# A change to a kernel

A Trainium2 kernel in raw Bass for eight cores. Each change is traced through the code before it is run; then its result is given, and at the end why.

## The inputs

From the reference program:

~~~python
kernel_name = 'mk_adaln_d1_jaxref_2048_6e315a'
~~~

The reference program's inputs, by name, type and shape, before any split over the cores:

~~~text
L0_attn_x: float32 [8, 2048, 2048]
L0_attn_Wq: float32 [2048, 2048]
L0_attn_Wk: float32 [2048, 2048]
L0_attn_Wv: float32 [2048, 2048]
L0_attn_Wo: float32 [2048, 2048]
L0_ffn_router_weight: float32 [8, 2048]
L0_ffn_gate_up_proj: float32 [8, 2816, 2048]
L0_ffn_down_proj: float32 [8, 2048, 1408]
L0_ffn_sh_gate_w: float32 [5632, 2048]
L0_ffn_sh_up_w: float32 [5632, 2048]
L0_ffn_sh_down_w: float32 [2048, 5632]
L0_ffn_shared_gate_w: float32 [1, 2048]
L0_c: float32 [8, 2048]
L0_wmod: float32 [2048, 12288]
~~~

## The kernel

This version passes the check below. Parts that the changes do not touch are left out, as marked.

~~~python
import contextlib
import numpy as np
import concourse.bass as bass
import concourse.mybir as mybir
from concourse.bass_utils import run_bass_kernel_spmd
F32 = mybir.dt.float32
F16 = mybir.dt.float16
I32 = mybir.dt.int32
I8 = mybir.dt.int8
AF = mybir.ActivationFunctionType
ALU = mybir.AluOpType
AX = mybir.AxisListType.X
KC = 16
S = 2048
D = 2048
# ... lines 16 to 22 left out
RING_ATT = 5
RING_FFN = 7
# ... lines 25 to 33 left out
MODC = {0: "sa", 1: "ca", 2: "ga", 3: "sb", 4: "cb", 5: "gb"}
MODF = (1, 2, 4, 5, 7, 8, 10, 11)
COLOF = {"sa": 0, "ca": 16, "sb": 32, "cb": 48}
SEMS = (
    "cons_in", "c_in", "cf_in", "smask_in", "rtsg_in", "siluc_ok", "silucb_ok",
    "group_done", "w_used", "mrow_ok", "modcol_ok", "gate_ok",
    "ln_stat", "ln_aggr", "rs_ok", "ln_rec", "xn_ok", "t1_ok", "hsc_ok",
    "k_ok", "kv_ok", "scan_ok", "vhat_ok", "wog_ok", "x1_ok", "t2_ok",
    "route", "sig_ok", "e2_ok", "gidx_ok",
    "sil_ok", "hid_ok", "ts_ok", "ssil_ok", "shid_ok", "y_ok", "yd_ok", "dw_in",
    "r_ok", "rsum_ok", "gated_ok", "base_ok", "ftmp_ok", "fin_ok", "eps_ok",
    "vv_ok", "mod_used",
)
def gate_or_up(q, n):
    return ("G", q, n // 2, "gu"[n % 2], (0, 1, 2, 3))
def program():
# ... lines 50 to 65 stand in the diff
    for t in range(4):
        p += [("WO", t, (0, 1))]
    for t in range(4):
        p += [("WO", t, (2, 3)), ("LN", 16 + t)]
    for t in range(4, 16):
        if t % 2 == 0:
            p += [("T2", t // 2 - 2)]
        p += [("WO", t, (0, 1, 2, 3)), ("LN", 16 + t)]
    p += [("T2", 6)]
    p += [("FFN",)]
    order = [0, 12, 1, 8, 2, 13, 3, 9, 4, 14, 5, 10, 6, 11, 7]
    first = order[0]
# ... lines 78 to 106 left out
    for q in range(NQ - 1):
        if q:
            shared += [gate_or_up(q, n) for n in range(2 * IM)]
        shared += [("D", q, pn, part) for pn in range(4) for part in range(4)]
# ... lines 111 to 117 left out
    p += [("D", 3, pn, part) for pn in range(4) for part in range(4)]
# ... lines 119 to 123 left out
    for st in prog:
# ... lines 125 to 142 left out
def cover(steps):
    out = list(steps)
    for st in steps:
        if st[0] == "SG" and st[2] == 0:
            i = out.index(st)
# ... lines 148 to 154 left out
def spread(a, cost, b, time):
    suma, sumb = sum(map(cost, a)), sum(map(time, b))
    out, ia, done, at = [], 0, 0.0, 0.0
    for x in b:
        while ia < len(a) and done * sumb <= at * suma:
            done += cost(a[ia])
# ... lines 161 to 167 left out
class Plan:
    def __init__(self, prog):
        self.g, self.freed, self.load, self.used, self.source = {}, [], {}, [], []
        self.place, self.turn, self.before = [], [], []
        self.last_in, self.ring, self.next = {}, RING_ATT, 0
        self.count = {}
        self.y = {}
        self.sd_order = []
        self.wused = 0
        self.slotno, self.tileno = {}, {}
        for st in prog:
            kind = st[0]
            if kind == "MOD":
# ... lines 181 to 189 stand in the diff
                        self.weights(("mod", fs, kk), ("WMOD", fs, kk), "group_done", self.last)
            elif kind == "COL":
                self.group(("col", st[1]), "modcol_ok")
            elif kind == "T1":
                for b in range(4):
                    self.group(("t1", st[1], b), "t1_ok")
            elif kind == "QKV":
                f, c = st[1:]
                for w, sem in (("k", "k_ok"), ("v", "kv_ok"), ("q", "vhat_ok")):
                    self.group((w, f, c), sem)
                    if c == 0:
                        self.weights((w, f), ("QKV", f, "kvq".index(w)), "group_done", 0)
                    if c == 3:
                        self.used[self.load[w, f]] = ("group_done", self.last)
            elif kind == "WO":
                for pn in st[2]:
                    self.group(("wo", st[1], pn), "x1_ok")
            elif kind == "T2":
                for b in range(4):
                    self.group(("t2", st[1], b), "t2_ok", 4)
            elif kind == "RT":
                self.group("rt", "route")
# ... lines 212 to 217 left out
            elif kind == "TK":
                self.group("tk", "gidx_ok")
            elif kind == "G":
                q, i, w, cs = st[1:]
                for c in cs:
                    self.group((w, q, i, c), "sil_ok" if w == "g" else "hid_ok")
# ... lines 224 to 228 left out
            elif kind == "TS":
# ... lines 230 to 233 left out
                for b in range(2):
                    self.group(("ts", s, t, b), "ts_ok", 8)
            elif kind == "SG":
                s, i = st[1:]
                for w, sem in (("sg", "ssil_ok"), ("su", "shid_ok")):
                    self.group((w, s, i), sem)
                    self.weights((w, s, i), ("GU", s, 2 * i + (w == "su")), "group_done", self.last)
            elif kind == "SD":
                s, pn = st[1:]
                for t in range(SIZES[s]):
                    self.y["sd", s, pn, t] = len(self.y)
                    self.group(("sd", s, pn, t), "y_ok")
                for kg in range(3):
                    self.weights(("sd", s, pn, kg), ("DN", s, pn, kg), "group_done", self.last)
            elif kind == "D":
                q, pn, part = st[1:]
                for t in range(4 * part, 4 * part + 4):
                    if q < 3:
                        self.y["d", q, pn, t] = len(self.y)
                    self.group(("d", q, pn, t), ("y_ok", "yd_ok", "yd_ok", "ftmp_ok")[q])
    def group(self, key, sem, by=1):
        self.count[sem] = self.count.get(sem, 0) + by
        self.g[key] = len(self.freed)
        self.freed.append((sem, self.count[sem]))
        self.last = len(self.freed)
# ... lines 259 to 278 left out
def _build():
# ... lines 280 to 286 left out
    def dram(name, shape, dtype, kind="ExternalInput"):
        return nc.dram_tensor(name, shape, dtype, kind=kind).ap()
    X = dram("X", [S, D], F32)
# ... lines 290 to 311 left out
    rb = [sbuf("rb0", [128, 32768], I8), sbuf("rb1", [128, 32768], I8)]
    s1 = sbuf("s1", [128, 4096], I8)
    wring = sbuf("wring", [128, RING_FFN * 4096], I8)
    late = wring[:, RING_ATT * 4096:RING_FFN * 4096]
    gab = sbuf("gab", [128, 4096], I8)
    gb16 = sbuf("gb16", [128, 2048], F16)
    def carve(region, off, dtype, *shape):
        n = int(np.prod(shape)) * (2 if dtype == F16 else 4)
        ap = region[:, off:off + n].bitcast(dtype)
        if len(shape) == 2:
            ap = ap.rearrange("p (a b) -> p a b", b=shape[-1])
# ... lines 323 to 330 stand in the diff
    kst = [carve(ra, 100352 + 1024 * i, F16, 512) for i in range(2)]
    kv = [carve(late, 2048 * i, F32, 512) for i in range(2)]
    kvt = [carve(late, 4096 + 2048 * i, F32, 512) for i in range(2)]
    mring = [carve(ra, 65536 + 4096 * i, F16, 2, 1024) for i in range(8)]
    vh = [carve(rb[i], 0, F16, KC, 1024) for i in range(2)]
    wo_t = [carve(ra, 65536, F16, KC, 512), carve(ra, 81920, F16, KC, 512),
            carve(ra, 0, F16, KC, 512), carve(ra, 16384, F16, KC, 512)]
    x1t = [carve(ra, 32768 + 8192 * i, F32, 2048) for i in range(4)]
    xn2 = [carve(late, 0, F16, 2048), carve(late, 4096, F16, 2048),
           carve(ra, 98304, F16, 2048), carve(s1, 0, F16, 2048)]
    ga16 = carve(gab, 0, F16, 2048)
    h2 = vh
    hid = carve(ra, 0, F16, IM, 2048)
    xg = carve(ra, 45056, F16, KC, 512)
# ... lines 345 to 394 left out
    ident, ones1, tri = cons[:, 0:128], cons[:, 128:256], cons[:, 256:384]
# ... lines 396 to 400 left out
    modv = sbuf("modv", [128, 64], F32)
    stats = sbuf("stats", [128, 24], F32)
    mv = sbuf("mv", [128, 2], F32)
    rs = sbuf("rs", [128, 1], F32)
    rr = sbuf("rr", [128, 1], F32)
    eps = sbuf("eps", [128, 1], F32)
    ps = [stack.enter_context(nc.psum_tensor(f"ps{i}", [128, 512], F32)).ap()
          for i in range(NBANK)]
    sem = {n: stack.enter_context(nc.semaphore(n)) for n in SEMS}
    def sems(name, n):
        return [stack.enter_context(nc.semaphore(f"{name}{i}")) for i in range(n)]
# ... lines 412 to 418 stand in the diff
    stag_in = sems("stag_in", 2)
    yst_sent = sems("yst_sent", NYST)
    dr_in = sems("dr_in", 2)
    prev_in = sems("prev_in", NPREV)
    yg_in = sems("yg_in", 2)
    sht_in = sems("sht_in", 2)
    x1h_in = sems("x1h_in", 2)
    base_sent = sems("base_sent", 2)
    fb_in = sems("fb_in", NFB)
    fb_sent = sems("fb_sent", NFB)
    def bank(key):
        return ps[pl.g[key] % NBANK]
    def bank16(key):
        return bank(key).bitcast(F16)
    def done(key):
        return pl.g[key] + 1
# ... lines 435 to 441 left out
    LAST_QKV = done(("q", 15, 3))
    LAST_WO = done(("wo", 15, 3))
    LAST_SD = done(("sd", order[-1], 3, SIZES[order[-1]] - 1))
    LAST_TS = done(("ts", order[-1], SIZES[order[-1]] - 1, 1))
    N_Y = len(pl.y)
    def ysent(y):
        return yst_sent[y % NYST], 16 * (y // NYST + 1)
    def pe_program():
        pe = nc.tensor
        def wait_bank(key):
            g = pl.g[key]
            if g >= NBANK:
                name, value = pl.freed[g - NBANK]
                pe.wait_ge(sem[name], value)
        def wait_load(key):
# ... lines 457 to 472 stand in the diff
                    pe.wait_ge(mod_in[kk], 16 * (fs - 3))
                    w = mring[kk]
                for j in range(2):
                    k = 2 * kk + j
                    lhs = siluc[:, k:k + 1] if row else silucb[:, k, :]
                    ma = pe.matmul(a, lhs, w[:, j, 0:512], start=(k == 0), stop=(k == KC - 1))
# ... lines 479 to 492 stand in the diff
            for b in range(4):
                wait_bank(("t1", p, b))
                for kk in range(4):
                    for j in range(2):
# ... lines 497 to 511 stand in the diff
                m.then_inc(sem["group_done"], 1)
        def wo(t, pns):
            v, c0 = vtile(t)
            pe.wait_ge(sem["vhat_ok"], 64)
            for pn in pns:
                pe.wait_ge(wo_in[pn], 64)
                wait_bank(("wo", t, pn))
                for k in range(KC):
                    m = pe.matmul(bank(("wo", t, pn)), v[:, k, c0:c0 + 128], wo_t[pn][:, k, :],
                                  start=(k == 0), stop=(k == KC - 1))
                m.then_inc(sem["group_done"], 1)
        def t2(p):
            pe.wait_ge(sem["xn_ok"], 16 + 2 * p + 2)
            for b in range(4):
                wait_bank(("t2", p, b))
                for kk in range(4):
                    for j in range(2):
                        k = 4 * b + kk
                        m = pe.transpose(
                            bank16(("t2", p, b))[:, kk * 256 + j * 128:kk * 256 + (j + 1) * 128],
                            xn2[(2 * p + j) % 4][:, k * 128:(k + 1) * 128], ident)
                m.then_inc(sem["group_done"], 1)
        def router():
# ... lines 535 to 537 left out
            for t in range(NT):
                v, c0 = vtile(t)
                for k in range(KC):
                    m = pe.matmul(bank("rt")[:, t * 16:t * 16 + 9], v[:, k, c0:c0 + 128],
                                  rtsg[:, k * 9:(k + 1) * 9], start=(k == 0),
                                  stop=(k == KC - 1))
            m.then_inc(sem["group_done"], 1)
        def prefix():
# ... lines 546 to 548 left out
            pe.matmul(bank("pfx")[:, 0:128], tri, flat, start=True, stop=True)
            pe.matmul(bank("pfx")[:, 128:256], ones1, flat, start=True,
                      stop=True).then_inc(sem["group_done"], 1)
        def tokens():
            wait_bank("tk")
            pe.wait_ge(sem["route"], R_TOK)
            for j in range(2 * NT):
                m = pe.matmul(bank("tk")[:, 0:NROWT], ohl[:, j, :], ohh[:, j, :],
                              start=(j == 0), stop=(j == 2 * NT - 1))
            m.then_inc(sem["group_done"], 1)
        def gate_up(q, i, w, cs):
            n = wait_load((w, q, i))
            for c in cs:
# ... lines 562 to 565 left out
                for k in range(KC):
                    m = pe.matmul(bank((w, q, i, c)), slot3(n, KC, 128)[:, k, :],
                                  v[:, k, (c % 2) * 512:(c % 2 + 1) * 512],
                                  start=(k == 0), stop=(k == KC - 1))
                m.then_inc(sem["group_done"], 1)
        def slot_tr(s, t):
            m = pl.tileno[s, t]
            pe.wait_ge(stag_in[m % 2], 16 * (m // 2 + 1))
            for b in range(2):
                wait_bank(("ts", s, t, b))
                for kk in range(8):
                    k = 8 * b + kk
                    x = pe.transpose(bank16(("ts", s, t, b))[:, kk * 128:(kk + 1) * 128],
                                     stag[m % 2][:, k * 128:(k + 1) * 128], ident)
                x.then_inc(sem["group_done"], 1)
        def slot_gate_up(s, i):
            wd = SIZES[s] * 128
            pe.wait_ge(sem["ts_ok"], KC * (pl.tileno[s, SIZES[s] - 1] + 1))
            for w in ("sg", "su"):
                n = wait_load((w, s, i))
                wait_bank((w, s, i))
                for k in range(KC):
                    m = pe.matmul(bank((w, s, i))[:, 0:wd], slot3(n, KC, 128)[:, k, :],
                                  xg[:, k, 0:wd], start=(k == 0), stop=(k == KC - 1))
                m.then_inc(sem["group_done"], 1)
        def slot_down(s, pn):
            pe.wait_ge(sem["shid_ok"], IM * (pl.slotno[s] + 1))
            n = [wait_load(("sd", s, pn, kg)) for kg in range(3)]
            for t in range(SIZES[s]):
                wait_bank(("sd", s, pn, t))
                for k in range(IM):
                    m = pe.matmul(bank(("sd", s, pn, t)), hids[:, k, t * 128:(t + 1) * 128],
                                  slot(n[k // 4])[:, (k % 4) * 512:(k % 4 + 1) * 512],
                                  start=(k == 0), stop=(k == IM - 1))
                m.then_inc(sem["group_done"], 1)
        def shared_down(q, pn, part):
            pe.wait_ge(sem["hid_ok"], 4 * IM * (q + 1))
            if (q, pn) in RING_PANELS:
                w = dr[pn - 1]
                pe.wait_ge(dr_in[pn - 1], 48)
            else:
                w = dw
                pe.wait_ge(sem["dw_in"], 48 * (4 * q + pn + 1 - (2 if (q, pn) == (3, 3) else 0)))
            for t in range(4 * part, 4 * part + 4):
                wait_bank(("d", q, pn, t))
                for k in range(IM):
                    m = pe.matmul(bank(("d", q, pn, t)), hid[:, k, t * 128:(t + 1) * 128],
                                  w[:, k, :], start=(k == 0), stop=(k == IM - 1))
# ... lines 614 to 620 stand in the diff
        for st in prog:
            kind, a = st[0], st[1:]
            if kind == "MOD":
                mod(*a)
            elif kind == "COL":
                col(*a)
            elif kind == "T1":
                t1(*a)
            elif kind == "QKV":
                qkv(*a)
            elif kind == "WO":
# ... lines 632 to 642 left out
            elif kind == "TS":
                slot_tr(*a)
            elif kind == "SG":
                slot_gate_up(*a)
            elif kind == "SD":
                slot_down(*a)
            elif kind == "D":
                shared_down(*a)
    def act_program():
        act = nc.scalar
        nrow = [0]
# ... lines 654 to 661 stand in the diff
            nrow[0] += 1
            for h in range(2):
# ... lines 664 to 669 stand in the diff
                act.copy(h1[:, 4 * b:4 * b + 4, p * 256:(p + 1) * 256],
                         bank16(("t1", p, b)).rearrange("p (k c) -> p k c", c=256)).then_inc(
                             sem["t1_ok"], 1)
        def qkv(f, c):
            n = f * 4 + c
            act.wait_ge(sem["group_done"], done(("k", f, c)))
            if n >= 2:
                act.wait_ge(sem["kv_ok"], n - 1)
            act.copy(kst[n % 2], bank(("k", f, c))).then_inc(sem["k_ok"], 1)
        def t2(p):
            v, c0 = vh[p // 4], (p % 4) * 256
            act.wait_ge(sem["modcol_ok"], 8)
            for k in range(KC):
                b = k // 4
                if k % 4 == 0:
                    act.wait_ge(sem["group_done"], done(("t2", p, b)))
                act.activation(v[:, k, c0:c0 + 256],
                               bank16(("t2", p, b))[:, (k % 4) * 256:(k % 4 + 1) * 256],
                               AF.Identity,
                               bias=modv[:, COLOF["sb"] + k:COLOF["sb"] + k + 1],
                               scale=modv[:, COLOF["cb"] + k:COLOF["cb"] + k + 1]).then_inc(
# ... lines 691 to 696 left out
        def gate(q, i, cs):
            for c in cs:
                n = (q * IM + i) * 4 + c
                act.wait_ge(sem["group_done"], done(("g", q, i, c)))
                if n >= 4:
                    act.wait_ge(sem["hid_ok"], n - 3)
                act.activation(sgt[c], bank(("g", q, i, c)), AF.Silu).then_inc(sem["sil_ok"], 1)
        def slot_gate_up(s, i):
            n = pl.slotno[s] * IM + i
            wd = SIZES[s] * 128
            act.wait_ge(sem["group_done"], done(("sg", s, i)))
            if n >= 2:
                act.wait_ge(sem["shid_ok"], n - 1)
            act.activation(ssgt[n % 2][:, 0:wd], bank(("sg", s, i))[:, 0:wd],
# ... lines 711 to 714 left out
        def slot_down(s, pn):
            for t in range(SIZES[s]):
                y = pl.y["sd", s, pn, t]
                act.wait_ge(sem["group_done"], done(("sd", s, pn, t)))
                wait_yst(y)
                act.copy(yst[y % NYST], bank(("sd", s, pn, t))).then_inc(sem["y_ok"], 1)
        def shared_down(pn, part):
            for t in range(4 * part, 4 * part + 4):
                y = pl.y["d", 0, pn, t]
                act.wait_ge(sem["group_done"], done(("d", 0, pn, t)))
                wait_yst(y)
                act.activation(yst[y % NYST], bank(("d", 0, pn, t)), AF.Copy,
                               scale=sig[:, t:t + 1]).then_inc(sem["y_ok"], 1)
        act.wait_ge(sem["c_in"], 16)
        act.activation(siluc, craw, AF.Silu).then_inc(sem["siluc_ok"], 1)
        act.wait_ge(sem["eps_ok"], 1)
        for st in prog:
            kind, a = st[0], st[1:]
# ... lines 733 to 739 stand in the diff
                qkv(*a)
            elif kind == "T2":
                t2(*a)
            elif kind == "R" and a[0] == "top":
                top()
            elif kind == "G" and a[2] == "g":
                gate(a[0], a[1], a[3])
            elif kind == "SG":
                slot_gate_up(*a)
            elif kind == "SD":
                slot_down(*a)
            elif kind == "D" and a[0] == 0:
                shared_down(a[1], a[2])
    def dve_program():
        dve = nc.vector
        rn = [0]
# ... lines 756 to 764 stand in the diff
                dve.wait_ge(sem["ln_aggr"], t)
            for j in range(4):
                m = dve.bn_stats(stats[:, 6 * j:6 * j + 6], src[:, 512 * j:512 * (j + 1)])
            m.then_inc(sem["ln_stat"], 1)
            dve.wait_ge(sem["ln_stat"], t + 1)
            if t:
                dve.wait_ge(sem["xn_ok"], t)
            dve.bn_aggr(mv, stats).then_inc(sem["ln_aggr"], 1)
            dve.wait_ge(sem["rs_ok"], t + 1)
# ... lines 774 to 782 stand in the diff
                    dve.wait_ge(sem["group_done"], done(("t2", n // 2 - 2, 3)))
                    dve.wait_ge(h2n_sent[n % 4], 16 * (n // 4))
            dve.tensor_scalar(dst, src, mv[:, 0:1], rr, op0=ALU.subtract,
                              op1=ALU.mult).then_inc(sem["xn_ok"], 1)
        def mod(fs):
            if MODC[fs // 2] in COLOF:
                return
            dst = ga16 if MODC[fs // 2] == "ga" else gb16
            for h in range(2):
                o = (fs % 2) * 1024 + h * 512
                g = dst[:, o:o + 512]
                b = bank(("mod", fs, h))
                dve.wait_ge(sem["group_done"], done(("mod", fs, h)))
                dve.tensor_scalar(g, b, 0.0, 2.0, op0=ALU.is_ge, op1=ALU.mult).then_inc(
                    sem["gate_ok"], 1)
                dve.wait_ge(sem["gate_ok"], gates[0] + 1)
                dve.scalar_tensor_tensor(b, g, -1.0, b, op0=ALU.add, op1=ALU.mult).then_inc(
                    sem["gate_ok"], 1)
                dve.wait_ge(sem["gate_ok"], gates[0] + 2)
                dve.tensor_single_scalar(b, b, 0.25, ALU.max).then_inc(sem["gate_ok"], 1)
                dve.wait_ge(sem["gate_ok"], gates[0] + 3)
# ... lines 804 to 822 stand in the diff
            n = f * 4 + c
            dve.wait_ge(sem["k_ok"], n + 1)
            dve.wait_ge(sem["group_done"], done(("v", f, c)))
            if n >= 2:
                dve.wait_ge(sem["scan_ok"], n - 1)
            dve.tensor_mul(kv[n % 2], kst[n % 2], bank(("v", f, c))).then_inc(sem["kv_ok"], 1)
            dve.wait_ge(sem["kv_ok"], n + 1)
            if n >= 2:
                dve.wait_ge(sem["vhat_ok"], n - 1)
            if n:
                dve.wait_ge(sem["scan_ok"], n)
            start = kvt[(n - 1) % 2][:, 511:512] if c else 0.0
            dve.tensor_tensor_scan(kvt[n % 2], kv[n % 2],
                                   ones1[:, 0:1].broadcast_to([128, 512]), start,
                                   op0=ALU.add, op1=ALU.mult).then_inc(sem["scan_ok"], 1)
            dve.wait_ge(sem["scan_ok"], n + 1)
            dve.wait_ge(sem["group_done"], done(("q", f, c)))
            dve.scalar_tensor_tensor(vh[c // 2][:, f, (c % 2) * 512:(c % 2 + 1) * 512],
                                     bank(("q", f, c)), DENOM, kvt[n % 2], op0=ALU.mult,
                                     op1=ALU.mult).then_inc(sem["vhat_ok"], 1)
        def wo(t, pns):
            for pn in pns:
                cols = slice(pn * 512, (pn + 1) * 512)
                b = bank(("wo", t, pn))
                dve.wait_ge(sem["gate_ok"], 16)
                dve.wait_ge(sem["group_done"], done(("wo", t, pn)))
# ... lines 849 to 852 left out
                dve.tensor_tensor(x1t[t % 4][:, cols], b, x1t[t % 4][:, cols],
                                  op=ALU.add).then_inc(sem["x1_ok"], 1)
# ... lines 855 to 863 left out
        def top():
            lr = lgt[:, :, 0:8]
            m1, m2, mx, dd, e2, tmp = v16
            dve.wait_ge(sem["group_done"], done("rt"))
            dve.wait_ge(sem["group_done"], done(("t2", 7, 3)))
            for i in range(4):
                dve.wait_ge(h2n_sent[i], 64)
            seq(dve.tensor_copy(lgt, bank("rt")[:, 0:256].rearrange(
# ... lines 872 to 877 left out
            seq(dve.scalar_tensor_tensor(rL2, rM1, -1e30, lr, op0=ALU.mult, op1=ALU.add))
# ... lines 879 to 884 left out
            seq(dve.tensor_tensor(rMh, rM1, rM2, op=ALU.add))
            dve.wait_ge(sem["e2_ok"], 1)
            seq(dve.tensor_single_scalar(tmp, e2, 1.0, ALU.add))
            seq(dve.reciprocal(w1, tmp))
            seq(dve.tensor_mul(w2, e2, w1))
        def rank():
            dve.wait_ge(sem["group_done"], done("pfx"))
            b = bank("pfx")
# ... lines 893 to 895 left out
            seq(dve.tensor_tensor_scan(rP.rearrange("p a b -> p (a b)"), smask,
                                       rT.rearrange("p a b -> p (a b)"), 0.0,
                                       op0=ALU.mult, op1=ALU.add))
# ... lines 899 to 901 left out
            seq(dve.tensor_tensor(rC, b[:, 0:128].rearrange("p (t e) -> p t e", e=8), rC,
                                  op=ALU.add))
            seq(dve.tensor_copy(rpos, rC))
            seq(dve.tensor_single_scalar(v8i, n8, 127.0, ALU.add))
# ... lines 906 to 911 left out
        def greedy(s):
# ... lines 913 to 920 left out
            seq(dve.scalar_tensor_tensor(mx, v1[1], -1000.0, mx, op0=ALU.mult, op1=ALU.add))
            seq(dve.scalar_tensor_tensor(dl, vv, base, oh, op0=ALU.add, op1=ALU.mult))
            seq(dve.tensor_tensor(rG, rC, wide8(taken), op=ALU.is_ge))
            seq(dve.tensor_mul(rG, rG, wide8(dl)))
            seq(dve.tensor_tensor(rpos, rpos, rG, op=ALU.add))
            seq(dve.scalar_tensor_tensor(taken, oh, z, taken, op0=ALU.mult, op1=ALU.add))
            seq(dve.scalar_tensor_tensor(rem, oh, -z, rem, op0=ALU.mult, op1=ALU.add))
            dve.scalar_tensor_tensor(oh, oh, z, dl, op0=ALU.mult, op1=ALU.add).then_inc(
# ... lines 929 to 933 left out
        def pos():
# ... lines 935 to 957 left out
            seq(dve.tensor_scalar(exs, exs, -1.0, 8.0, op0=ALU.mult, op1=ALU.add))
            def ids(dst, n, base):
                e = exs.unsqueeze(2).broadcast_to([128, NSL, n])
                b = base.unsqueeze(1).broadcast_to([128, NSL, n])
                seq(dve.scalar_tensor_tensor(dst, e, 128.0 * n, b, op0=ALU.mult, op1=ALU.add))
# ... lines 963 to 965 left out
        def slot_tokens():
            dve.wait_ge(sem["group_done"], done("tk"))
            dve.tensor_copy(gidx, bank("tk")[:, 0:NROWT]).then_inc(sem["gidx_ok"], 1)
        def gated_up(q, i, cs):
            if q == 0 and i == 8:
                for j in range(4):
                    dve.wait_ge(x1_sent[j], 64)
            for c in cs:
                n = (q * IM + i) * 4 + c
                dve.wait_ge(sem["sil_ok"], n + 1)
                dve.wait_ge(sem["group_done"], done(("u", q, i, c)))
# ... lines 977 to 982 stand in the diff
                dve.tensor_scalar(xg[:, k, t * 128:(t + 1) * 128],
                                  bank16(("ts", s, t, k // 8))[:, (k % 8) * 128:(k % 8 + 1) * 128],
                                  modv[:, COLOF["cb"] + k:COLOF["cb"] + k + 1],
                                  modv[:, COLOF["sb"] + k:COLOF["sb"] + k + 1],
                                  op0=ALU.mult, op1=ALU.add).then_inc(sem["ts_ok"], 1)
        def slot_gate_up(s, i):
            n = pl.slotno[s] * IM + i
            wd = SIZES[s] * 128
            dve.wait_ge(sem["ssil_ok"], n + 1)
            dve.wait_ge(sem["group_done"], done(("su", s, i)))
            dve.tensor_mul(hids[:, i, 0:wd], ssgt[n % 2][:, 0:wd],
                           bank(("su", s, i))[:, 0:wd]).then_inc(sem["shid_ok"], 1)
        def shared_more(q, pn, part):
            for t in range(4 * part, 4 * part + 4):
                y = pl.y["d", q, pn, t]
                n = ((q - 1) * 4 + pn) * NT + t
                dve.wait_ge(sem["group_done"], done(("d", q, pn, t)))
                dve.wait_ge(prev_in[n % NPREV], 16 * (n // NPREV + 1))
                dve.wait_ge(*ysent(y - NYST))
                dve.scalar_tensor_tensor(yst[y % NYST], bank(("d", q, pn, t)), sig[:, t:t + 1],
                                         prev[n % NPREV], op0=ALU.mult, op1=ALU.add).then_inc(
                                             sem["yd_ok"], 1)
        def base(t):
# ... lines 1006 to 1009 left out
            dve.scalar_tensor_tensor(yb[t % 2], yb[t % 2], w2[:, t:t + 1], ya[t % 2],
                                     op0=ALU.mult, op1=ALU.add).then_inc(sem["r_ok"], 1)
            dve.wait_ge(sem["r_ok"], 2 * t + 2)
            dve.wait_ge(sht_in[t % 2], 16 * (t // 2 + 1))
            dve.tensor_tensor(sht[t % 2], sht[t % 2], yb[t % 2], op=ALU.add).then_inc(
                sem["rsum_ok"], 1)
            dve.wait_ge(sem["rsum_ok"], t + 1)
            for h in range(2):
# ... lines 1018 to 1025 left out
                dve.tensor_tensor(x1h[n % 2], x1h[n % 2], gated, op=ALU.add).then_inc(
                    sem["base_ok"], 1)
        def finish(pn, part):
            if pn == 0 and part == 0:
                for i in range(2):
                    dve.wait_ge(base_sent[i], 16 * NT)
            for t in range(4 * part, 4 * part + 4):
# ... lines 1033 to 1035 left out
                dve.wait_ge(sem["group_done"], done(("d", 3, pn, t)))
                dve.scalar_tensor_tensor(ftmp[e % 2], bank(("d", 3, pn, t)), sig[:, t:t + 1],
# ... lines 1038 to 1040 left out
                dve.wait_ge(sem["ftmp_ok"], e + 1)
                dve.tensor_tensor(fbuf[e % NFB], ftmp[e % 2], fbuf[e % NFB],
                                  op=ALU.add).then_inc(sem["fin_ok"], 1)
        x1_no = {}
        dve.memset(eps, EPS).then_inc(sem["eps_ok"], 1)
        dve.wait_ge(sem["siluc_ok"], 1)
        dve.tensor_copy(silucb, siluc.unsqueeze(2).broadcast_to([128, KC, 128])).then_inc(
            sem["silucb_ok"], 1)
        dve.wait_ge(sem["cons_in"], 16)
        dve.wait_ge(sem["cf_in"], 16)
        for st in prog:
            kind, a = st[0], st[1:]
# ... lines 1053 to 1063 stand in the diff
                wo(*a)
            elif kind == "R":
                {"top": top, "rank": rank, "slot": greedy, "pos": pos}[a[0]](*a[1:])
            elif kind == "G" and a[2] == "u":
                gated_up(a[0], a[1], a[3])
            elif kind == "TK":
                slot_tokens()
            elif kind == "TS":
                slot_tr(*a)
            elif kind == "SG":
                slot_gate_up(*a)
            elif kind == "B":
# ... lines 1076 to 1080 left out
    def pool_program():
# ... lines 1082 to 1084 left out
        def load(key):
# ... lines 1086 to 1089 left out
            elif pl.place[n] == RING_ATT:
                gp.wait_ge(sem["group_done"], done(("t2", 7, 3)))
# ... lines 1092 to 1094 left out
            src = pl.source[n]
            what = src[0]
            dst = slot(n)
            into = slot_in[pl.place[n]]
            if what == "WMOD":
                gp.dma_start(dst, WMOD[src[1], src[2]]).then_inc(into, 16)
            elif what == "QKV":
                gp.dma_start(dst, WQKV[src[1], src[2]]).then_inc(into, 16)
            elif what == "SHGU":
                gp.dma_start(dst, SHGU[src[1]]).then_inc(into, 16)
            elif what == "GU":
                s, j = src[1:]
                gp.indirect_dma_start(dst, None, GUP, column(idg[:, s, j:j + 1]),
# ... lines 1108 to 1110 left out
            elif src[3] < 2:
                s, pn, kg = src[1:]
                gp.indirect_dma_start(dst, None, DWA,
# ... lines 1114 to 1116 left out
            else:
                s, pn, kg = src[1:]
                gp.indirect_dma_start(dst[:, 0:1536], None, DWB,
# ... lines 1120 to 1122 left out
        def mod_load(fs, kk):
            if fs > 4 and kk < 7:
                gp.wait_ge(sem["mod_used"], 7 * (fs - 5) + kk + 1)
            elif fs > 4:
                gp.wait_ge(sem["group_done"], done(("mod", fs - 1, 1)))
            gp.dma_start(mring[kk], WMOD[fs, kk].rearrange(
                "p (j c) -> p j c", c=1024)).then_inc(mod_in[kk], 16)
        def wo_load(n):
            pn, kg = n // 4, n % 4
            if n == 0:
                gp.wait_ge(sem["group_done"], done(("mod", 11, 1)))
            if n == 8:
                gp.wait_ge(sem["group_done"], LAST_QKV)
            gp.dma_start(wo_t[pn][:, 4 * kg:4 * kg + 4, :],
                         WO[n].rearrange("p (k c) -> p k c", c=512)).then_inc(wo_in[pn], 16)
        def gather(s, t):
# ... lines 1139 to 1145 left out
            if m >= 2:
                gp.wait_ge(sem["group_done"], done(("ts", *tiles[m - 2], 1)))
            gp.indirect_dma_start(stag[m % 2], None, H2N, column(gidx[:, row:row + 1])).then_inc(
                stag_in[m % 2], 16)
        def down_load(q, pn):
            if (q, pn) in RING_PANELS:
                dst, into = dr[pn - 1], dr_in[pn - 1]
                gp.wait_ge(sem["group_done"], done(("u", 3, IM - 1, 3)))
            else:
                dst, into = dw, sem["dw_in"]
                if (q, pn) == (3, 3):
                    gp.wait_ge(sem["group_done"], done(("d", 3, 0, NT - 1)))
                elif q or pn:
                    gp.wait_ge(sem["group_done"], done(("d", q - (pn == 0), (pn - 1) % 4, NT - 1)))
            for k0, k1 in ((0, 4), (4, 8), (8, IM)):
                gp.dma_start(dst[:, k0:k1, :], SHD[q, pn][:, k0:k1, :]).then_inc(into, 16)
        def y_gather(t):
            if t == 0:
                gp.wait_ge(sem["group_done"], LAST_SD)
                for y in range(N_Y - NYST, N_Y):
                    gp.wait_ge(*ysent(y))
            if t >= 2:
                gp.wait_ge(sem["rsum_ok"], t - 1)
            gp.indirect_dma_start(ya[t % 2], None, Y, column(posi[:, 0, t:t + 1])).then_inc(
                yg_in[t % 2], 16)
            gp.indirect_dma_start(yb[t % 2], None, Y, column(posi[:, 1, t:t + 1])).then_inc(
                yg_in[t % 2], 16)
        tiles = [e for e, _ in sorted(pl.tileno.items(), key=lambda x: x[1])]
        gup_end = gp.to_reg(NE * 22 * 128 - 1)
        dwa_end = gp.to_reg(NE * 8 * 128 - 1)
        dwb_end = gp.to_reg(NE * 4 * 128 - 1)
# ... lines 1177 to 1183 stand in the diff
                        mod_load(a[0], kk)
            elif kind == "QKV":
                if a[1] == 0:
                    for w in "kvq":
                        load((w, a[0]))
            elif kind == "WOLD":
                wo_load(*a)
            elif kind == "G":
                if 0 in a[3]:
                    load((a[2], a[0], a[1]))
            elif kind == "GA":
                gather(*a)
            elif kind == "SG":
                load(("sg", *a))
                load(("su", *a))
            elif kind == "SD":
                for kg in range(3):
                    load(("sd", *a, kg))
            elif kind == "DL":
                down_load(*a)
            elif kind == "B":
                y_gather(*a)
# ... lines 1206 to 1214 stand in the diff
                sp.wait_ge(sem["xn_ok"], 16 + t - 3)
            sp.dma_start(x1t[t % 4], X[t * 128:(t + 1) * 128, :]).then_inc(xr_in[t % 4], 16)
        def ln2_out(t):
            sp.wait_ge(sem["x1_ok"], 8 + 2 * (t + 1) if t < 4 else 16 + 4 * (t - 3))
            sp.dma_start(X1[t * 128:(t + 1) * 128, :], x1t[t % 4]).then_inc(x1_sent[t % 4], 16)
            sp.wait_ge(sem["xn_ok"], 16 + t + 1)
            sp.dma_start(H2N[t * 128:(t + 1) * 128, :], xn2[t % 4]).then_inc(h2n_sent[t % 4], 16)
            if t + 4 < 16:
                x_again(t + 4)
        ny = {"y_ok": 0, "yd_ok": 0}
        def y_store(y, dst, name):
            ny[name] += 1
            sp.wait_ge(sem[name], ny[name])
            sp.dma_start(dst, yst[y % NYST]).then_inc(yst_sent[y % NYST], 16)
        def prev_load(q, pn, t):
            n = ((q - 1) * 4 + pn) * NT + t
            if n == 0:
                sp.wait_ge(sem["t2_ok"], 128)
                sp.wait_ge(h2n_sent[3], 64)
            if n >= NPREV:
                sp.wait_ge(sem["yd_ok"], n - NPREV + 1)
            sp.wait_ge(*ysent(pl.y["d", q - 1, pn, t]))
            sp.dma_start(prev[n % NPREV],
                         SH[t * 128:(t + 1) * 128, pn * 512:(pn + 1) * 512]).then_inc(
                             prev_in[n % NPREV], 16)
        def x1_half(n):
            t, h = n // 2, n % 2
            if n >= 2:
                sp.wait_ge(base_sent[n % 2], 16 * (n // 2))
            sp.dma_start(x1h[n % 2], X1[t * 128:(t + 1) * 128,
                                        h * 1024:(h + 1) * 1024]).then_inc(x1h_in[n % 2], 16)
        def sh_load(t):
            if t >= 2:
                sp.wait_ge(sem["gated_ok"], 2 * t - 2)
            sp.dma_start(sht[t % 2], SH[t * 128:(t + 1) * 128, :]).then_inc(sht_in[t % 2], 16)
        def base(t):
            if t == 0:
                sp.wait_ge(sem["group_done"], LAST_SD)
                for y in range(N_Y - NYST, N_Y):
                    sp.wait_ge(*ysent(y))
# ... lines 1255 to 1259 left out
            for n in (2 * t, 2 * t + 1):
                h = n % 2
                sp.wait_ge(sem["base_ok"], n + 1)
                sp.dma_start(X1[t * 128:(t + 1) * 128, h * 1024:(h + 1) * 1024],
# ... lines 1264 to 1267 left out
        def f_load(e):
            t, pn = fin[e]
            if e == 0:
                for i in range(2):
                    sp.wait_ge(base_sent[i], 16 * NT)
            if e >= NFB:
                sp.wait_ge(fb_sent[e % NFB], 16 * (e // NFB))
            sp.dma_start(fbuf[e % NFB],
                         X1[t * 128:(t + 1) * 128, pn * 512:(pn + 1) * 512]).then_inc(
                             fb_in[e % NFB], 16)
        def f_store(e):
            t, pn = fin[e]
            sp.wait_ge(sem["fin_ok"], e + 1)
            sp.dma_start(OUT[t * 128:(t + 1) * 128, pn * 512:(pn + 1) * 512],
                         fbuf[e % NFB]).then_inc(fb_sent[e % NFB], 16)
        sp.dma_start(craw, CC).then_inc(sem["c_in"], 16)
        sp.dma_start(cons, CONSTS).then_inc(sem["cons_in"], 16)
        sp.dma_start(cf, CF).then_inc(sem["cf_in"], 16)
        for t in range(16):
            x_load(t)
        sp.wait_ge(sem["group_done"], LAST_QKV)
        for t in range(4):
            x_again(t)
        for st in prog:
# ... lines 1292 to 1294 left out
            elif kind == "RT":
                sp.wait_ge(sem["group_done"], done(("t2", 7, 3)))
                sp.dma_start(smask, SMASK).then_inc(sem["smask_in"], 16)
                sp.dma_start(iota, IOTA).then_inc(sem["smask_in"], 16)
# ... lines 1299 to 1304 left out
            elif kind == "D" and a[0] < 3:
                q, pn, part = a
                tiles = range(4 * part, 4 * part + 4)
# ... lines 1308 to 1323 left out
        for i in range(NFB):
            sp.wait_ge(fb_sent[i], 16 * len(range(i, len(fin), NFB)))
# ... lines 1326 to 1337 left out
def _prep_inputs(ins):
# ... lines 1339 to 1384 left out
    for b in range(8):
        m = dict(shared)
        m["X"] = np.ascontiguousarray(x[b])
# ... lines 1388 to 1396 left out
~~~

## The check

Each version is built for the chip and then run in the instruction-level simulator with its race detector on. The run must end, and the outputs must be finite and agree with the reference within bounds. A version can fail by a data race, a semaphore race, a deadlock, NaN or inf, wrong values, a read of memory that it has not written, or a refusal by the build. The simulator fills memory that was never written with NaN and refuses most reads of bytes that still belong to an earlier tile.

## Change 1, to the kernel above

~~~diff
--- before.py
+++ after.py
@@ -50,16 +50,18 @@
     p = []
     for q in range(8):
         p += [("LN", 2 * q), ("LN", 2 * q + 1), ("T1", q)]
+        p += [("MOD", q // 2, q % 2 * 4, q % 2 * 4 + 4)]
         if q % 2 == 1:
-            p += [("MOD", q // 2), ("COL", q // 2)]
-    p += [("HSC",)]
-    for f in range(16):
+            p += [("COL", q // 2)]
+    p += [("HSC", 0), ("HSC", 1), ("QKV", 0, 0), ("HSC", 2), ("QKV", 0, 1), ("HSC", 3),
+          ("QKV", 0, 2), ("QKV", 0, 3)]
+    for f in range(1, 16):
         for c in range(4):
             p += [("QKV", f, c)]
             if c == 0 and f - 1 in MODF and MODC[(4 + MODF.index(f - 1)) // 2] in COLOF:
                 p += [("COL", 4 + MODF.index(f - 1))]
         if f in MODF:
-            p += [("MOD", 4 + MODF.index(f))]
+            p += [("MOD", 4 + MODF.index(f), 0, 8)]
         if f >= 12:
             p += [("WOLD", 2 * (f - 12)), ("WOLD", 2 * (f - 12) + 1)]
     p += [("WOLD", n) for n in range(8, 16)]
@@ -181,9 +183,10 @@
                 fs = st[1]
                 sem = "mrow_ok" if MODC[fs // 2] in COLOF else "gate_ok"
                 by = 1 if sem == "mrow_ok" else 4
-                self.group(("mod", fs, 0), sem, by)
-                self.group(("mod", fs, 1), sem, by)
-                for kk in range(8 if fs < 4 else 0):
+                if st[3] == 8:
+                    self.group(("mod", fs, 0), sem, by)
+                    self.group(("mod", fs, 1), sem, by)
+                for kk in range(*st[2:]) if fs < 4 else ():
                     if kk < 7:
                         self.weights(("mod", fs, kk), ("WMOD", fs, kk), *self.use())
                     else:
@@ -323,8 +326,9 @@
         if len(shape) == 3:
             ap = ap.rearrange("p (a b c) -> p a b c", b=shape[1], c=shape[2])
         return ap
-    xt = [carve(rb[0], 8192 * i, F32, 2048) for i in range(4)]
-    xn = [carve(late, 4096 * i, F16, 2048) for i in range(2)]
+    xt = ([carve(rb[0], 8192 * i, F32, 2048) for i in range(4)]
+          + [carve(rb[1], 8192 * i, F32, 2048) for i in range(2)])
+    xn = [carve(rb[1], 16384 + 4096 * i, F16, 2048) for i in range(4)]
     silucb = carve(s1, 0, F16, KC, 128)
     mrow = carve(ra, 98304, F16, 1024)
     h1 = carve(ra, 0, F16, KC, 2048)
@@ -412,7 +416,7 @@
     mod_in = sems("mod_in", 8)
     slot_in = sems("slot_in", RING_FFN)
     wo_in = sems("wo_in", 4)
-    xt_in = sems("xt_in", 4)
+    xt_in = sems("xt_in", 6)
     xr_in = sems("xr_in", 4)
     x1_sent = sems("x1_sent", 4)
     h2n_sent = sems("h2n_sent", 4)
@@ -457,16 +461,17 @@
             n = pl.load[key]
             pe.wait_ge(slot_in[pl.place[n]], 16 * pl.turn[n])
             return n
-        def mod(fs):
+        def mod(fs, kk0, kk1):
             row = MODC[fs // 2] in COLOF
             a, b = bank(("mod", fs, 0)), bank(("mod", fs, 1))
             if row:
                 a, b = a[0:1, :], b[0:1, :]
             else:
                 pe.wait_ge(sem["silucb_ok"], 1)
-            wait_bank(("mod", fs, 0))
-            wait_bank(("mod", fs, 1))
-            for kk in range(8):
+            if kk0 == 0:
+                wait_bank(("mod", fs, 0))
+                wait_bank(("mod", fs, 1))
+            for kk in range(kk0, kk1):
                 if fs < 4:
                     w = slot3(wait_load(("mod", fs, kk)), 2, 1024)
                 else:
@@ -479,14 +484,19 @@
                     mb = pe.matmul(b, lhs, w[:, j, 512:1024], start=(k == 0), stop=(k == KC - 1))
                 if kk < 7:
                     mb.then_inc(sem["w_used" if fs < 4 else "mod_used"], 1)
-            ma.then_inc(sem["group_done"], 1)
-            mb.then_inc(sem["group_done"], 1)
+            if kk1 == 8:
+                ma.then_inc(sem["group_done"], 1)
+                mb.then_inc(sem["group_done"], 1)
         def col(fs):
             wait_bank(("col", fs))
             pe.wait_ge(sem["mrow_ok"], mrow_no[fs])
             for j in range(8):
+                one = MODC[fs // 2] in ("ca", "cb")
                 m = pe.matmul(bank(("col", fs))[:, j:j + 1], mrow[0:1, j * 128:(j + 1) * 128],
-                              ones1[0:1, 0:1], start=True, stop=True)
+                              ones1[0:1, 0:1], start=True, stop=not one)
+                if one:
+                    m = pe.matmul(bank(("col", fs))[:, j:j + 1], ones1[0:1, :],
+                                  ones1[0:1, 0:1], start=False, stop=True)
             m.then_inc(sem["group_done"], 1)
         def t1(p):
             pe.wait_ge(sem["xn_ok"], 2 * p + 2)
@@ -497,15 +507,15 @@
                         k = 4 * b + kk
                         m = pe.transpose(
                             bank16(("t1", p, b))[:, kk * 256 + j * 128:kk * 256 + (j + 1) * 128],
-                            xn[j][:, k * 128:(k + 1) * 128], ident)
+                            xn[(2 * p + j) % 4][:, k * 128:(k + 1) * 128], ident)
                 m.then_inc(sem["group_done"], 1)
         def qkv(f, c):
             for w in "kvq":
                 n = wait_load((w, f))
                 wait_bank((w, f, c))
                 for k in range(KC):
-                    if f == 0 and c == 0 and w == "k":
-                        pe.wait_ge(sem["hsc_ok"], k + 1)
+                    if f == 0 and w == "k":
+                        pe.wait_ge(sem["hsc_ok"], KC * c + k + 1)
                     m = pe.matmul(bank((w, f, c)), slot3(n, KC, 128)[:, k, :],
                                   h1[:, k, c * 512:(c + 1) * 512],
                                   start=(k == 0), stop=(k == KC - 1))
@@ -614,7 +624,7 @@
                 m.then_inc(sem["group_done"], 1)
         mrow_no = {}
         for st in prog:
-            if st[0] == "MOD" and MODC[st[1] // 2] in COLOF:
+            if st[0] == "MOD" and MODC[st[1] // 2] in COLOF and st[3] == 8:
                 mrow_no[st[1]] = 2 * (len(mrow_no) + 1)
         pe.wait_ge(sem["cons_in"], 16)
         pe.wait_ge(sem["siluc_ok"], 1)
@@ -654,8 +664,8 @@
         def ln(t):
             act.wait_ge(sem["ln_aggr"], t + 1)
             act.activation(rs, mv[:, 1:2], AF.Sqrt, bias=eps).then_inc(sem["rs_ok"], 1)
-        def mod(fs):
-            if MODC[fs // 2] not in COLOF:
+        def mod(fs, kk1):
+            if MODC[fs // 2] not in COLOF or kk1 < 8:
                 return
             if nrow[0]:
                 act.wait_ge(sem["modcol_ok"], nrow[0])
@@ -664,6 +674,11 @@
                 act.wait_ge(sem["group_done"], done(("mod", fs, h)))
                 act.copy(mrow[0:1, h * 512:(h + 1) * 512],
                          bank(("mod", fs, h))[0:1, :]).then_inc(sem["mrow_ok"], 1)
+        def col(fs):
+            c0 = COLOF[MODC[fs // 2]] + 8 * (fs % 2)
+            act.wait_ge(sem["group_done"], done(("col", fs)))
+            act.copy(modv[:, c0:c0 + 8], bank(("col", fs))[:, 0:8]).then_inc(
+                sem["modcol_ok"], 1)
         def t1(p):
             for b in range(4):
                 act.wait_ge(sem["group_done"], done(("t1", p, b)))
@@ -733,7 +748,9 @@
             if kind == "LN":
                 ln(*a)
             elif kind == "MOD":
-                mod(*a)
+                mod(a[0], a[2])
+            elif kind == "COL":
+                col(*a)
             elif kind == "T1":
                 t1(*a)
             elif kind == "QKV":
@@ -756,9 +773,9 @@
         gates = [0]
         nh = [0]
         def ln(t):
-            src, n = (xt[t % 4], t) if t < 16 else (x1t[t % 4], t - 16)
+            src, n = (xt[t % 6], t) if t < 16 else (x1t[t % 4], t - 16)
             if t < 16:
-                dve.wait_ge(xt_in[t % 4], 16 * (t // 4 + 1))
+                dve.wait_ge(xt_in[t % 6], 16 * (t // 6 + 1))
             else:
                 dve.wait_ge(sem["x1_ok"], x1_no[n])
             if t:
@@ -774,9 +791,9 @@
             dve.reciprocal(rr, rs).then_inc(sem["ln_rec"], 1)
             dve.wait_ge(sem["ln_rec"], t + 1)
             if t < 16:
-                dst = xn[t % 2]
-                if t >= 2:
-                    dve.wait_ge(sem["group_done"], done(("t1", t // 2 - 1, 3)))
+                dst = xn[t % 4]
+                if t >= 4:
+                    dve.wait_ge(sem["group_done"], done(("t1", t // 2 - 2, 3)))
             else:
                 dst = xn2[n % 4]
                 if n >= 4:
@@ -804,19 +821,12 @@
                 dve.scalar_tensor_tensor(g, g, -1.0, b, op0=ALU.add, op1=ALU.mult).then_inc(
                     sem["gate_ok"], 1)
                 gates[0] += 4
-        def col(fs):
-            v = MODC[fs // 2]
-            c0 = COLOF[v] + 8 * (fs % 2)
-            dve.wait_ge(sem["group_done"], done(("col", fs)))
-            dve.tensor_single_scalar(modv[:, c0:c0 + 8], bank(("col", fs))[:, 0:8],
-                                     1.0 if v in ("ca", "cb") else 0.0, ALU.add).then_inc(
-                                         sem["modcol_ok"], 1)
-        def hscale():
-            dve.wait_ge(sem["t1_ok"], 32)
+        def hscale(c):
+            dve.wait_ge(sem["t1_ok"], 8 * (c + 1))
             dve.wait_ge(sem["modcol_ok"], 4)
             for k in range(KC):
-                dve.tensor_scalar(h1[:, k, :], h1[:, k, :],
-                                  modv[:, COLOF["ca"] + k:COLOF["ca"] + k + 1],
+                part = h1[:, k, c * 512:(c + 1) * 512]
+                dve.tensor_scalar(part, part, modv[:, COLOF["ca"] + k:COLOF["ca"] + k + 1],
                                   modv[:, COLOF["sa"] + k:COLOF["sa"] + k + 1],
                                   op0=ALU.mult, op1=ALU.add).then_inc(sem["hsc_ok"], 1)
         def qkv(f, c):
@@ -977,6 +987,7 @@
                 dve.tensor_mul(hid[:, i, c * 512:(c + 1) * 512], sgt[c],
                                bank(("u", q, i, c))).then_inc(sem["hid_ok"], 1)
         def slot_tr(s, t):
+            dve.wait_ge(sem["modcol_ok"], 8)
             for k in range(KC):
                 if k % 8 == 0:
                     dve.wait_ge(sem["group_done"], done(("ts", s, t, k // 8)))
@@ -1053,11 +1064,9 @@
             if kind == "LN":
                 ln(*a)
             elif kind == "MOD":
-                mod(*a)
-            elif kind == "COL":
-                col(*a)
+                mod(a[0])
             elif kind == "HSC":
-                hscale()
+                hscale(*a)
             elif kind == "QKV":
                 qkv(*a)
             elif kind == "WO":
@@ -1177,7 +1186,7 @@
         for st in prog:
             kind, a = st[0], st[1:]
             if kind == "MOD":
-                for kk in range(8):
+                for kk in range(a[1], a[2]):
                     if a[0] < 4:
                         load(("mod", a[0], kk))
                     else:
@@ -1206,9 +1215,9 @@
     def sp_program():
         sp = nc.sync
         def x_load(t):
-            if t >= 4:
-                sp.wait_ge(sem["xn_ok"], t - 3)
-            sp.dma_start(xt[t % 4], X[t * 128:(t + 1) * 128, :]).then_inc(xt_in[t % 4], 16)
+            if t >= 6:
+                sp.wait_ge(sem["xn_ok"], t - 5)
+            sp.dma_start(xt[t % 6], X[t * 128:(t + 1) * 128, :]).then_inc(xt_in[t % 6], 16)
         def x_again(t):
             if t >= 4:
                 sp.wait_ge(x1_sent[t % 4], 16 * (t // 4))
~~~

### Trace

1. The hunks, in order.
- `program`: each of MOD 0–3 is split into `(fs,0,4)` and `(fs,4,8)`, one half after each T1. COL stays after the second half. HSC becomes four 512-column pieces mixed with QKV of f=0. Later MODs carry `0, 8`.
- `Plan`: the MOD groups are registered only when `st[3] == 8`; weights are registered per half.
- Buffers: `xt` grows to six (two in `rb[1]`); `xn` grows to four and moves from `late` to `rb[1]`; `xt_in` has six semaphores.
- PE: `mod` takes a range; `col` gains a ones matmul for ca/cb; `t1` indexes `xn` mod 4; `qkv` waits on `hsc_ok` per c; `mrow_no` is filtered.
- ACT: `mod` is skipped for a first half; a new `col` copies PSUM to `modv`.
- DVE: `ln` depths change; `col` is removed; `hscale(c)` is new; `slot_tr` waits on `modcol_ok`.
- Pool and SP: load ranges and `x_load` depth.

2. Group numbers and banks. T1 0 has groups 0–3, T1 1 has 4–7, MOD 0 has 8 and 9, COL 0 has 10. PE starts MOD 0 between the two T1s, before groups 4–7. Does a T1 group land in an open accumulation bank? `NBANK` is defined in a left-out line. PSUM has eight 2 KiB banks per partition, and each `ps` tensor fills one; with eight, groups 8 and 9 use banks 0 and 1, while T1 1 uses 4–7. `wait_bank` at `kk0 == 0` takes `freed[0]` and `freed[1]`, which are `t1_ok` 1 and 2 from T1 0, already issued.
Middle: T1 2 is 11–14, T1 3 is 15–18 (banks 7,0,1,2), MOD 1 is 19, 20 (banks 3,4), waiting for `freed[11]` and `freed[12]`, both T1 2. Last: T1 6 is 33–36, T1 7 is 37–40 (banks 5,6,7,0), MOD 3 is 41, 42 (banks 1,2). Disjoint every time. For a smaller bank count of 6 or 7, MOD 0 lands on banks 2,3 or 1,2, against T1 1 on 4,5,0,1 or 4,5,6,0; also disjoint.

3. Accumulation over the gap. The second half begins with k=8, so `start=False`. The Trainium skill's PSUM page says a matmul without `first_mm` adds where the bit is set, and that a first matmul clears only its own bank. The T1 transposes between go to other banks, so the partial sum survives. `stop` comes with k=15 in the second half.

4. `group_done` order. The increments of `ma` and `mb` sit under `if kk1 == 8:`, matching registration after the second T1. `self.last` for kk=7 is read after both groups exist. For kk<7, `mb.then_inc(sem["w_used" ...])` runs in the same sequence as `self.use()` is called; the body of `use` is left out, but the call order is unchanged. Pool's `range(a[1], a[2])` gives 0–3 then 4–7, the same list as the Plan's `range(*st[2:])`. For fs≥4 the range is 0–8, as before.

5. `mrow_no`: the filter leaves one entry per fs, giving 2, 4, 6, 8 and then 10–16 for fs 6–9. ACT's `nrow` is incremented after the early return on `kk1 < 8`, so it counts once per row MOD.

6. Can ACT hang on its own semaphore? `act.wait_ge(sem["modcol_ok"], nrow[0])` before MOD 1's copy needs COL 0, which precedes it in ACT's program. COL 0 needs PE's col, which needs `mrow_ok` 2 from ACT's preceding MOD. PE's col bank wait, group 10, is `freed[2]`, `t1_ok` 3. No later LN is needed for PE to finish MOD 0; ACT blocking there only delays `rs_ok` for LN 4. The later COLs, 6 to 9, all stand before the next row MOD (COL 6 after QKV 5,0 and MOD 7 after QKV 5,3). No cycle.

7. The ones matmul. For ca/cb: lhsT `ones1[0:1, :]` is [1,128] and rhs is [1,1], so 1.0 is added to all 128 outputs of column j. `ones1` is a slice of `cons`, awaited by `cons_in`, and is already an operand of the same col matmul, so dtypes agree. Column j's start matmul sets its bits and the add follows at once; column j+1's start clears bits of the bank, but column j is complete and its data remain. The increment is on the last `m`. The result is mod + 1, as `tensor_single_scalar(..., 1.0, ALU.add)` gave; for sa/sb only the first matmul runs, with `stop=True`.

8. ACT `col` reads PSUM and writes fp32 SBUF, legal for ScalarE. Who reads `modv`? `hscale` waits `modcol_ok` 4, `t2` on ACT waits 8, and `slot_tr` on DVE now waits 8. That last wait covers the producer, which is now on ACT. The eight COLs are fs 0,1,2,3,6,7,8,9, so 8 is reachable.

9. `xt` ring. t=6 overwrites slot 0 after `xn_ok` 1; t=15 uses slot 3 (last held tile 9) after `xn_ok` 10. The DVE wait for t=15 is `xt_in[3] >= 48`; loads of tiles 3, 9, 15 give 48. The second load on a semaphore is issued only after the first was consumed, so no increments mix.

10. `xn` ring. t=4 writes slot 0 after T1 0's last group; t=15 writes slot 3 after `done(("t1", 5, 3))`, whose tiles are 10 and 11, and tile 11 is slot 3. PE's `xn[(2 * p + j) % 4]` for p=7 reads slots 2 and 3, tiles 14 and 15. Correct.

11. Aliases in `rb`. `xt` 4–5 take bytes 0–16384 of `rb[1]`, and `xn` takes 16384–32768, which just fills it. `vh[0]` and `vh[1]` cover the same buffers. Does QKV 0,0 overwrite a live tile, now that HSC 0 waits only for `t1_ok` 8? `hscale` also waits `modcol_ok` 4. That fourth increment is ACT's copy after `group_done` of COL 3, which PE issues after T1 7 and after `xn_ok` 16. All DVE reads of `xt`, and all PE reads of `xn`, are therefore finished before DVE's first `vh` write. Other carvings in left-out lines cannot be checked; `late` now holds only `kv`/`kvt` in this phase.

12. `hscale(c)`: 512 columns are T1 pairs 2c and 2c+1, i.e. 8 groups; `t1_ok >= 8 * (c + 1)` is exactly that. It is in place, with identical input and output patterns. PE's k matmul at (c,k) waits `KC * c + k + 1`, e.g. 33 for c=2, k=0 and 64 at the end; v and q of f=0 follow it, and every f≥1 follows 64.

13. Mixed order of HSC and QKV. DVE does HSC 0, 1, QKV 0,0, HSC 2, QKV 0,1, HSC 3, QKV 0,2. PE for c=2 needs HSC 2, which DVE reaches after QKV 0,0. That needs only PE's c=0 groups and ACT's k copy. PE's bank waits there name c=0 or c=1 consumers, which also precede. DVE runs HSC 3 after QKV 0,1, whose groups PE issues without HSC 3. No cycle.

14. Removed code: DVE `col` with its waits is gone and DVE dispatch no longer names COL; `freed` keeps `modcol_ok`, still incremented once per COL. DVE `mod(a[0])` is called twice for fs<4 and returns at once.

15. Weighing. No fault stands. The riskiest access is DVE's `vh` write over `rb` while `xt`/`xn` were recently read, closed by `dve.wait_ge(sem["modcol_ok"], 4)`. Left-out carvings of `rb[1]` remain a small risk. The forecast is a pass.

Verdict before the run: it passes the check (chance of passing: 87 in 100).

### Result

The version passed the check. It also gave the right result on a Trainium2 chip.

## Why change 1 passed

A near version deadlocked:

~~~text
DeadlockException: Deadlock detected!
simulate(): machine quiescent with 5 timeline(s) still parked — deadlock:
  Core 0: PE waits for ACT, ACT waits for PE.
  Core 0: PE is stuck at I-154 (EventSemaphore, just before kernel.py:495): mrow_ok (Sem109) is 2 and must be >= 4. ACT I-24805 (TensorCopy, kernel.py:675) would add 1, but comes 28 instructions after I-24777, where ACT is stuck; 13 more instructions would add to it.
  Core 0: ACT is stuck at I-24777 (EventSemaphore, just before kernel.py:680): group_done (Sem107) is 10 and must be >= 11. PE I-162 (Matmult, kernel.py:495) would add 1, but comes 8 instructions after I-154, where PE is stuck; 1540 more instructions would add to it.
[cut]
~~~

From that version to this one:

~~~diff
--- before.py
+++ after.py
@@ -625,5 +625,5 @@
         mrow_no = {}
         for st in prog:
-            if st[0] == "MOD" and MODC[st[1] // 2] in COLOF:
+            if st[0] == "MOD" and MODC[st[1] // 2] in COLOF and st[3] == 8:
                 mrow_no[st[1]] = 2 * (len(mrow_no) + 1)
         pe.wait_ge(sem["cons_in"], 16)
~~~

The riskiest point is a count. Each of MOD 0–3, all row MODs, is now two program steps, while ACT still makes only two `mrow_ok` increments per row MOD, because `if MODC[fs // 2] not in COLOF or kk1 < 8:` skips the first half. PE's target in `pe.wait_ge(sem["mrow_ok"], mrow_no[fs])` must count MODs, not halves. `and st[3] == 8` ensures that: fs 0 gets 2, fs 1 gets 4.

In the near version, which lacks that test, the loop assigns `mrow_no[0]` twice. The first half gives 2 * (0 + 1) = 2; at the second the dictionary already has one entry, so it becomes 4. COL 0 then waits for 4 when only MOD 0's two increments can have come. The message says just this: `mrow_ok` "is 2 and must be >= 4". ACT waits for `group_done` 11, which is COL 0, group 10, the one PE is holding; ACT's further `mrow_ok` copies come after that wait. The rule, that a wait must not ask for more than increments able to precede it can supply, comes from the code and the message.

The filtered version passed both the simulator and a chip run.

The trace in hindsight. The forecast was right. Step 5 decided it: "the filter leaves one entry per fs", the test whose absence deadlocks the near version; step 2's group 10 for COL 0 agrees with the message.

Step 13 is false under the eight banks of step 2: "PE's bank waits there name c=0 or c=1 consumers". The c=2 groups are 50, 51 and 52, so they wait on `freed[42]` (MOD 3), `freed[43]` (COL 3) and `freed[44]` (k at c=0). All three still precede, so the conclusion stands.

Step 2 rested on the unprinted `NBANK`, step 4 on the unprinted body of `use`, step 11 on unprinted carvings. The pass and the chip run show no fault there, without fixing the value of `NBANK`.

To carry over. When one program step is split into two of the same kind, check every loop over the program that derives a semaphore target from that kind. It must count only the part whose consumer makes the increments.
